# A change to a kernel

A Trainium2 kernel in raw Bass. Each change is traced through the code before it is run; then its result is given, and at the end why.

## The inputs

From the reference program:

~~~python
kernel_name = 'mk_vit_tower_cls_d1_tok_img256_r4_590122'
~~~

The reference program's inputs, by name, type and shape:

~~~text
x: float32 [16, 64, 56, 56]
cls_tok: float32 [1, 1, 64]
L0_tok_W1: float32 [576, 64]
L0_tok_b1: float32 [64]
L0_tok_W2: float32 [64, 576]
L0_tok_b2: float32 [576]
L0_tok_W3: float32 [576, 64]
L0_tok_b3: float32 [64]
L0_attn_w_norm1: float32 [64]
L0_attn_w_qkv: float32 [64, 192]
L0_attn_w_out: float32 [64, 64]
L0_attn_b_out: float32 [64]
L0_attn_w_norm2: float32 [64]
L0_ffn_router_w1: float32 [64, 32]
L0_ffn_router_b1: float32 [32]
L0_ffn_router_w2: float32 [32, 6]
L0_ffn_router_b2: float32 [6]
L0_ffn_expert_w1: float32 [6, 64, 64]
L0_ffn_expert_b1: float32 [6, 64]
L0_ffn_expert_w2: float32 [6, 64, 64]
L0_ffn_expert_b2: float32 [6, 64]
L0_ffn_expert_w3: float32 [6, 64, 64]
L0_ffn_expert_b3: float32 [6, 64]
~~~

## The kernel

This version passes the check below. Parts that the changes do not touch are left out, as marked.

~~~python
from contextlib import ExitStack
import numpy as np
import concourse.bass as bass
from concourse import mybir
F32 = mybir.dt.float32
F32R = mybir.dt.float32r
I32 = mybir.dt.int32
ALU = mybir.AluOpType
ACT = mybir.ActivationFunctionType
AX_X = mybir.AxisListType.X
B, C, H, W = 16, 64, 56, 56
HEADS, HD = 8, 8
E, RH = 6, 32
TOKENS = H * W + 1
P = 128
# ... lines 16 to 18 left out
N = ROWS * W
TILE, NT = 112, 4
PAIRS = B // 2
NCLS = PAIRS
UNITS = 9
XC_LEN = 9 * PW + W
XR_LEN = 7 * PW + W
EPS_LN, EPS_RMS, EPS_ATT = 1e-5, 1e-6, 1e-6
# ... lines 27 to 43 left out
def build(nc, xpad, pack, out):
    ctx = ExitStack()
    with ctx:
        def sb(name, shape, dt=F32):
            return ctx.enter_context(nc.sbuf_tensor(name, shape, dt))
        def sem(name):
            return ctx.enter_context(nc.semaphore(name))
        packed = sb("packed", [P, PACK_W])
        split_hi = sb("split_hi", [P, SPLIT_W], F32R)
        split_lo = sb("split_lo", [P, SPLIT_W], F32R)
# ... lines 54 to 60 stand in the diff
        def hi_of(name, a=0, b=None):
            lo, hi = COLS[name]
            return split_hi[:, lo + a:(hi if b is None else lo + b)]
        def lo_of(name, a=0, b=None):
            lo, hi = COLS[name]
            return split_lo[:, lo + a:(hi if b is None else lo + b)]
# ... lines 67 to 69 left out
        h1 = sb("h1", [P, N])
        h1s = [sb(f"h1s{m}", [P, N], F32R) for m in range(2)]
# ... lines 72 to 74 left out
        hn_new = sb("hn_new", [P, N])
        q_new = sb("q_new", [P, N])
# ... lines 77 to 85 stand in the diff
        ek1 = sb("ek1", [TILE, NT, P])
        k_tok = sb("k_tok", [TILE, NT, P])
        v_tok = sb("v_tok", [TILE, NT, P + 2])
        kv_sum = sb("kv_sum", [P, P + 2])
        kv_cls = sb("kv_cls", [P, P + 2])
        ring = [sb(f"ring_{n}", [P, CHUNKS * N]) for n in ("h", "hn", "q")]
        cur = [sb(f"cur_{n}", [P, N]) for n in ("h", "hn", "q")]
        cls_h = cst("cls")
        cls_hn = sb("cls_hn", [P, NCLS])
# ... lines 95 to 118 left out
        ys = [sb(f"ys{m}", [P, N], F32R) for m in range(2)]
# ... lines 120 to 122 left out
        g_logit, g_shift, g_exp, g_p, g_e1, g_o1, g_rest, g_e2, g_o2, g_a, g_b, g_sum = (
# ... lines 124 to 126 left out
        g_max, g_tot, g_inv, g_top, g_i1, g_top2, g_i2, g_dif, g_ed, g_one, g_r1, g_r2 = (
            sb(f"gs_{n}", [TILE, G])
            for n in ("max", "tot", "inv", "top", "i1", "top2", "i2", "dif", "ed", "one", "r1", "r2"))
        g_parts = sb("g_parts", [TILE, NT, 2, 2 * E], F32R)
        gates_c = sb("gates_c", [4 * E, N], F32R)
# ... lines 132 to 135 left out
        out_t = sb("out_t", [TILE, NT * P])
        ps = ctx.enter_context(nc.psum_tensor("ps", [P, 8, 512], F32))
        S0, S1, L0, L1, M0, F5, F6, F7 = range(8)
        KV = (F7, F5)
# ... lines 140 to 148 stand in the diff
                             "varb_done", "rxc_done", "router_done", "logit_done", "gt_done", "fh1_done",
                             "fgb_done", "fh2_done", "fw3_done", "outt_done"))
        (h1hi_set, th_set, h_set, sqa_set, eq_set, ek_set, v_set, attc_set, sqb_set, sqc_set, yhi_set, rh_set,
         gexp_set, ged_set, gatesc_set, f1_set, f2_set, outt_set) = (
# ... lines 153 to 161 stand in the diff
         ylo_set, gate_step, gh_set, res_set) = (
# ... lines 163 to 170 stand in the diff
            if unit == UNITS - 1:
                return xp[:, :].rearrange("p (r c) -> p r c", c=PW)[:, :, 0:W]
            m, img = unit // 2, unit % 2
            if m < 3:
                return xc[img][:, :].rearrange("p (r c) -> p r c", c=PW)[:, m:m + ROWS, 0:W]
            return xr[img][:, :].rearrange("p (r c) -> p r c", c=PW)[:, :, 0:W]
        def as_rows(ap):
            return ap.rearrange("p (r c) -> p r c", c=W)
        def bank(b, n=N, p0=0, p1=P):
            return ps[p0:p1, b, 0:n]
        def half(img):
            return slice(64 * img, 64 * img + 64)
        FULL, CLS = (NT, TILE), (1, NCLS)
# ... lines 184 to 274 left out
            sp.wait_ge(out_stored, 32 + 32 * last + 16)
# ... lines 276 to 289 stand in the diff
                else:
                    pe.wait_ge(th_set, UNITS * s + u - 1)
                b = S0 + u % 2
                if u == UNITS - 1:
# ... lines 294 to 299 left out
                mm.then_inc(s_done, 1)
            def w3(s, u):
                pe.wait_ge(gated_set, UNITS * s + u + 1)
# ... lines 303 to 315 left out
            def to_channels(b, src, geo):
                nt, tw = geo
                for k in range(nt):
                    mm = pe.transpose(bank(b)[:, k * tw:(k + 1) * tw], src[0:tw, k * P:(k + 1) * P],
                                      ident[0:tw, 0:tw])
                return mm
            def center_a(s, geo, h):
                n = geo[0] * geo[1]
                if s is not 0:
                    pe.wait_ge(h_set, s + 1)
                    pe.wait_ge(kvsum_set, s)
                pe.matmul(bank(L1, n), cst("center"), h[:, 0:n], start=True, stop=True).then_inc(ctr_done, 1)
# ... lines 328 to 341 stand in the diff
                if t is not None:
                    pe.wait_ge(y_set, t + 1)
                for k in range(nt):
                    at = 2 * P * (k % 2)
                    mm = pe.matmul(ps[0:tw, KV[k // 2], at:at + 2 * P], u_a[:, k * tw:(k + 1) * tw],
                                   wqkv_n[:, P:3 * P], start=True, stop=True)
                mm.then_inc(kv_done, 1)
            def kv_outer(s, geo):
                nt, tw = geo if geo is FULL else (1, 1)
                pe.wait_ge(kf_set, 2 * s + 2)
                pe.wait_ge(v_set, s + 1)
                pe.wait_ge(qf_set, s + 1)
# ... lines 354 to 356 left out
                mm.then_inc(kvp_done, 1)
# ... lines 358 to 373 left out
            def att_channels(t, f):
                pe.wait_ge(att_set, 2 * t + 2)
                if f is not None:
                    pe.wait_ge(outt_set, f)
                to_channels(F6, att, FULL).then_inc(attc_done, 1)
            def out_proj(t, geo):
                n = geo[0] * geo[1]
                pe.wait_ge(attc_set, t + 1)
                if geo is CLS:
                    pe.wait_ge(res_set, t - 1)
                pe.matmul(bank(M0, n), cst("wo"), att_c[:, 0:n], start=True, stop=True).then_inc(wo_done, 1)
# ... lines 385 to 387 left out
            def spread_b(t, geo):
                pe.wait_ge(rxb_set, t + 1)
                to_channels(F5, rx_b, geo).then_inc(rxb_done, 1)
# ... lines 391 to 413 left out
            def logits(t, geo):
                nt, tw = geo
                pe.wait_ge(rh_set, t + 1)
                for k in range(nt):
                    mm = pe.matmul(ps[0:tw, F7, 2 * E * k:2 * E * (k + 1)], rh[:, k * tw:(k + 1) * tw],
                                   cst("rw2")[0:2 * RH, :], start=True, stop=True)
                mm.then_inc(logit_done, 1)
            def gates_channels(t, geo):
                nt, tw = geo
                pe.wait_ge(gate_step, GATE_STEPS * (t + 1))
# ... lines 424 to 428 left out
            def expert_h1(t, geo, j):
                n = geo[0] * geo[1]
                ep, img = j // 2, j % 2
                if j > 0:
                    pe.wait_ge(f1_set, E * t + j)
                for w in (hi_of, lo_of):
                    mm = pe.matmul(bank(S0, n), w("ew1", ep * P, (ep + 1) * P), ys[img][:, 0:n],
                                   start=(w is hi_of), stop=(w is lo_of))
# ... lines 437 to 443 stand in the diff
            def expert_h2(t, geo, j):
                n = geo[0] * geo[1]
                ep = j // 2
                pe.wait_ge(f1_set, E * t + j + 1)
                if j > 0:
                    pe.wait_ge(f2_set, E * t + j)
                pe.matmul(bank(S1, n), cst("ew2", ep * P, (ep + 1) * P), f1[j % 2][:, 0:n],
# ... lines 451 to 459 stand in the diff
                n = geo[0] * geo[1]
                ep, img = j // 2, j % 2
                pe.wait_ge(gh_set, E * t + j + 1)
                pe.matmul(bank(M0, n, 64 * img, 64 * img + 64), cst("ew3", ep * C, (ep + 1) * C), gh[j % 3][:, 0:n],
                          start=False, stop=(j >= E - 2)).then_inc(fw3_done, 1)
            def out_tokens(t, geo):
                nt, tw = geo
                pe.wait_ge(res_set, t + 1)
                for k in range(nt):
                    mm = pe.transpose(ps[0:tw, F6, k * P:(k + 1) * P], res[:, k * tw:(k + 1) * tw], ident)
# ... lines 470 to 483 stand in the diff
                if b: spread_b(t, geo_t)
                if a: w2(s, 7); w2(s, 8)
                if x: gates_channels(f, geo_f)
# ... lines 487 to 507 stand in the diff
                if x: out_tokens(f, geo_f)
            pe.wait_ge(pack_loaded, 16)
            pe.wait_ge(setup_dve, SETUP_DVE)
            for s_, n_ in ((attn_done, 1), (w3_done, UNITS)):
                pe.sem_inc(s_, n_)
            prime_pe = [w1_done, wo_done, ms_done, rxb_done, ctrb_done, varb_done, rxc_done, router_done,
                        logit_done, gt_done, attc_done, outt_done]
            for s_ in prime_pe:
                pe.sem_inc(s_, 1)
            pe.sem_inc(s_done, UNITS)
            for s_ in (fh1_done, fgb_done, fh2_done, fw3_done):
# ... lines 519 to 525 stand in the diff
            with pe.Fori(0, CHUNKS) as c:
# ... lines 527 to 541 left out
            step(None, last + 1, last, CLS, FULL)
            step(None, None, last + 1, FULL, CLS)
        @block.scalar
        def _(act):
# ... lines 546 to 552 stand in the diff
                act.wait_ge(gated_set, UNITS * s + u - 2)
                act.activation(th[u % 3][:, :], bank(S0 + u % 2), ACT.Tanh, bias=b2_half[:, m:m + 1],
                               scale=0.5).then_inc(th_set, 1)
            def unfold_out(s):
                act.wait_ge(w3_done, UNITS * (s + 1))
                act.wait_ge(ring_stored, 48 * s)
# ... lines 559 to 566 stand in the diff
            def exp_q(s, geo):
                n = geo[0] * geo[1]
                act.wait_ge(q_done, s + 1)
                act.activation(eq[:, 0:n], bank(L1, n), ACT.Exp).then_inc(eq_set, 1)
            def exp_k(s, geo):
                nt, tw = geo
                act.wait_ge(kv_done, s + 1)
# ... lines 574 to 580 left out
                if nt == 1:
                    act.sem_inc(ek_set, 1)
            def att_copy(t):
                act.wait_ge(attc_done, t + 1)
                act.activation(att_c[:, :], bank(F6), ACT.Copy).then_inc(attc_set, 1)
# ... lines 586 to 599 left out
            def router_relu(t, geo):
                n = geo[0] * geo[1]
                act.wait_ge(router_done, t + 1)
                act.activation(rh[:, 0:n], ps[0:2 * RH, F7, 0:n], ACT.Relu,
                               bias=cst("rb1")[0:2 * RH]).then_inc(rh_set, 1)
# ... lines 605 to 617 left out
            def relu1(t, geo, j):
                n = geo[0] * geo[1]
                act.wait_ge(fh1_done, E * t + j + 1)
                act.wait_ge(fh2_done, E * t + j - 1)
                act.activation(f1[j % 2][:, 0:n], bank(S0, n), ACT.Relu,
                               bias=cst("eb1")[:, j // 2:j // 2 + 1]).then_inc(f1_set, 1)
            def relu2(t, geo, j):
                n = geo[0] * geo[1]
                act.wait_ge(fh2_done, E * t + j + 1)
                act.wait_ge(gh_set, E * t + j - 1)
                act.activation(f2[j % 2][:, 0:n], bank(S1, n), ACT.Relu,
                               bias=cst("eb2")[:, j // 2:j // 2 + 1]).then_inc(f2_set, 1)
            def out_copy(t, geo):
                nt, tw = geo
                act.wait_ge(outt_done, t + 1)
                act.wait_ge(out_stored, 32 * t)
# ... lines 634 to 643 stand in the diff
                    act.activation(att_c[:, 0:NCLS], cls_att[:, :], ACT.Copy).then_inc(attc_set, 1)
                if x: gate_exp(f, geo_f)
# ... lines 646 to 654 stand in the diff
                if x: relu1(f, geo_f, 0); relu1(f, geo_f, 1); relu2(f, geo_f, 0)
                if a: center_a(s, FULL)
# ... lines 657 to 667 stand in the diff
            act.activation(w3_half[:, :], cst("w3"), ACT.Copy, scale=0.5).then_inc(setup_act, 1)
# ... lines 669 to 674 stand in the diff
                act.sem_inc(s_, 1)
            act.sem_inc(yhi_set, 2)
            act.sem_inc(f1_set, E)
            act.sem_inc(f2_set, E)
# ... lines 679 to 695 left out
            step(None, last + 1, last, CLS, FULL)
            step(None, None, last + 1, FULL, CLS)
        @block.gpsimd
# ... lines 699 to 708 stand in the diff
                pool.wait_ge(h3_set, t)
                pool.tensor_tensor(sum_b[:, 0:n], h[:, 0:n], h2[:, 0:n], ALU.add).then_inc(sumb_set, 1)
            def rms_b_(t, geo):
                nt, tw = geo
                pool.wait_ge(msb_set, t + 1)
                power(rms_b, ms_b, 2 * nt, tw).then_inc(rmsb_set, 1)
            def rstd_b_(t, geo):
# ... lines 716 to 721 stand in the diff
                pool.wait_ge(sumb_set, f + 1)
                pool.wait_ge(res_set, f)
                pool.tensor_tensor(h3_ffn[:, 0:n], nrm_b[:, 0:n], sum_b[:, 0:n], ALU.add).then_inc(h3f_set, 1)
            def step(s, t, f, geo_t=FULL, geo_f=FULL, h=cur[0]):
                if f is not None:
                    keep_h3(f, geo_f)
                if t is not None:
                    if f is not None:
# ... lines 730 to 742 stand in the diff
            with pool.Fori(1, CHUNKS) as c:
# ... lines 744 to 752 left out
            step(None, last + 1, last, CLS, FULL, cls_h)
            step(None, None, last + 1, FULL, CLS)
        @block.vector
# ... lines 756 to 764 stand in the diff
                                      h1s[img][half(img), :].bitcast(F32), ALU.subtract).then_inc(h1lo_set, 1)
            def gate_pixels(s, u):
                dve.wait_ge(th_set, UNITS * s + u + 1)
                dve.wait_ge(w3_done, UNITS * s + u - 2)
                dve.scalar_tensor_tensor(as_rows(gated[u % 3][:, :]), as_rows(th[u % 3][:, :]), 1.0, x_view(u),
                                         ALU.add, ALU.mult).then_inc(gated_set, 1)
            def deviations_a(s, geo):
# ... lines 772 to 796 stand in the diff
                dve.tensor_scalar(eq1[:, 0:n], eq[:, 0:n], 1.0, None, ALU.min).then_inc(eq1_set, 1)
                dve.wait_ge(eq1_set, s + 1)
                dve.scalar_tensor_tensor(q[:, 0:n], bank(L1, n), 1.0, eq1[:, 0:n], ALU.add, ALU.max).then_inc(qf_set, 1)
            def elu_k(s, geo):
# ... lines 801 to 803 left out
                dve.tensor_scalar(ek1[0:tw, 0:nt, :], ek[0:tw, 0:nt, :], 1.0, None, ALU.min).then_inc(ek1_set, 1)
                dve.wait_ge(ek1_set, s + 1)
                for b in range((nt + 1) // 2):
                    k = min(2, nt - 2 * b)
                    src = ps[0:tw, KV[b], 0:2 * P * k].rearrange("p (k c) -> p k c", k=k)
                    dve.scalar_tensor_tensor(k_tok[0:tw, 2 * b:2 * b + k, :], src[:, :, 0:P], 1.0,
                                             ek1[0:tw, 2 * b:2 * b + k, :], ALU.add, ALU.max).then_inc(kf_set, 1)
                if nt == 1:
                    dve.sem_inc(kf_set, 1)
# ... lines 813 to 839 left out
            def attended(t):
                dve.wait_ge(attn_done, t + 1)
                wide = P + 2 * HEADS
# ... lines 843 to 867 left out
            def spread_b(t, geo):
                nt, tw = geo
                dve.wait_ge(rmsb_set, t + 1)
                spread_copy(rx_b[0:tw, 0:nt * P], rms_b[0:tw, 0:2 * nt], nt, tw, rxb_set)
            def block_out(t, geo, f):
                n = geo[0] * geo[1]
                dve.wait_ge(rxb_done, t + 1)
                if f is not None:
                    dve.wait_ge(h3f_set, f + 1)
                dve.scalar_tensor_tensor(nrm_b[:, 0:n], h2[:, 0:n], cst("norm2"), bank(F5, n), ALU.mult,
                                         ALU.mult).then_inc(nrm_set, 1)
                dve.wait_ge(nrm_set, t + 1)
                dve.wait_ge(sumb_set, t + 1)
                dve.tensor_tensor(h3[:, 0:n], nrm_b[:, 0:n], sum_b[:, 0:n], ALU.add).then_inc(h3_set, 1)
            def variance_b(t, geo):
                nt, tw = geo
                dve.wait_ge(varb_done, t + 1)
                dve.tensor_scalar(var_b[0:tw, 0:2 * nt], ps[0:tw, F5, 0:2 * nt], EPS_LN, None,
                                  ALU.add).then_inc(varb_set, 1)
            def spread_c(t, geo):
                nt, tw = geo
                dve.wait_ge(rstdb_set, t + 1)
                spread_copy(rx_c[0:tw, 0:nt * P], rstd_b[0:tw, 0:2 * nt], nt, tw, rxc_set)
            def normed_b(t, geo):
# ... lines 892 to 905 stand in the diff
                def flat(x):
                    return x[0:tw, 0:w]
                def grp(x):
                    return x[0:tw, 0:w].rearrange("p (g e) -> p g e", e=E)
                def one(x):
                    return x[0:tw, 0:g]
                def wide(x):
                    return x[0:tw, 0:g].unsqueeze(2).to_broadcast([tw, g, E])
                def after(k):
                    dve.wait_ge(gate_step, GATE_STEPS * t + k)
                if part == 0:
                    dve.wait_ge(logit_done, t + 1)
                    dve.tensor_tensor(flat(g_logit), ps[0:tw, F7, 0:w], cst("rb2")[0:tw, 0:w],
                                      ALU.add).then_inc(gate_step, 1)
                    after(1)
# ... lines 921 to 980 stand in the diff
                dve.wait_ge(fgb_done, E * t + j + 1)
                dve.wait_ge(fw3_done, E * t + j - 2)
                dve.tensor_tensor(gh[j % 3][:, 0:n], f2[j % 2][:, 0:n], bank(F6, n), ALU.mult).then_inc(gh_set, 1)
            def result(t, geo):
# ... lines 985 to 987 left out
                dve.wait_ge(h3f_set, t + 1)
# ... lines 989 to 1028 stand in the diff
            dve.tensor_copy(split_hi[:, :], packed[:, 0:SPLIT_W]).then_inc(setup_dve, 1)
            dve.wait_ge(setup_dve, 1)
            dve.tensor_tensor(split_lo[:, :], packed[:, 0:SPLIT_W], split_hi[:, :].bitcast(F32),
                              ALU.subtract).then_inc(setup_dve, 1)
            dve.tensor_scalar(wqkv_n[:, :], cst("wqkv"), cst("norm1"), None, ALU.mult).then_inc(setup_dve, 1)
            dve.memset(exponent[:, :], -0.5).then_inc(setup_dve, 1)
            dve.memset(v_tok[:, :, :], 1.0).then_inc(setup_dve, 1)
            dve.wait_ge(setup_act, 2)
            dve.sem_inc(setup_dve, 2)
            dve.sem_inc(gated_set, UNITS)
            for s_ in (den_set, den_set, zed_set, att_set, att_set, h2_set, msb_set, rxb_set, nrm_set, h3_set,
# ... lines 1040 to 1052 stand in the diff
            dve.wait_ge(kvsum_set, 1)
            dve.tensor_copy(kv_sum[:, :], kv_cls[:, :]).then_inc(setup_dve, 1)
# ... lines 1055 to 1073 left out
def kernel(**inputs):
# ... lines 1075 to 1088 left out
    w1, w2, w3 = a["L0_tok_W1"].reshape(C, 9, C), a["L0_tok_W2"].reshape(C, C, 9), a["L0_tok_W3"].reshape(C, 9, C)
# ... lines 1090 to 1101 left out
    for img in range(2):
# ... lines 1103 to 1121 left out
    for part in range(2):
        for img in range(2):
# ... lines 1124 to 1129 left out
    for img in range(2):
# ... lines 1131 to 1156 left out
~~~

## The check

Each version is built for the chip and then run in the instruction-level simulator with its race detector on. The run must end, and the outputs must be finite and agree with the reference within bounds. A version can fail by a data race, a semaphore race, a deadlock, NaN or inf, wrong values, a read of memory that it has not written, or a refusal by the build. The simulator fills memory that was never written with NaN and refuses most reads of bytes that still belong to an earlier tile.

## Change 1, to the kernel above

~~~diff
--- before.py
+++ after.py
@@ -54,7 +54,7 @@
         w3_half = sb("w3_half", [P, 4 * C + P])
         wqkv_n = sb("wqkv_n", [P, 3 * P])
         b2_half = sb("b2_half", [P, 5])
-        exponent = sb("exponent", [TILE, 4 * NT])
+        exponent = sb("exponent", [TILE, 2 * NT])
         def cst(name, a=0, b=None):
             lo, hi = COLS[name]
             return packed[:, lo + a:(hi if b is None else lo + b)]
@@ -77,9 +77,12 @@
         sq_a = sb("sq_a", [P, N])
         xc_a = sb("xc_a", [P, N])
         u_a = sb("u_a", [P, N])
-        var_a = sb("var_a", [TILE, 4 * NT])
-        rstd_a = sb("rstd_a", [TILE, 4 * NT])
-        rx_a = sb("rx_a", [TILE, 2, NT * P])
+        var_u = sb("var_u", [TILE, 2 * NT])
+        var_h = sb("var_h", [TILE, 2 * NT])
+        rstd_u = sb("rstd_u", [TILE, 2 * NT])
+        rstd_h = sb("rstd_h", [TILE, 2 * NT])
+        rx_u = sb("rx_u", [TILE, NT * P])
+        rx_h = sb("rx_h", [TILE, NT * P])
         eq = sb("eq", [P, N])
         eq1 = sb("eq1", [P, N])
         ek = sb("ek", [TILE, NT, P])
@@ -140,9 +143,10 @@
         pack_loaded, x_loaded, cur_loaded = sem("pack_loaded"), sem("x_loaded"), sem("cur_loaded")
         ring_stored, out_stored = sem("ring_stored"), sem("out_stored")
         setup_dve, setup_act = sem("setup_dve"), sem("setup_act")
-        (w1_done, s_done, w3_done, ctr_done, vara_done, rxa_done, q_done, kv_done, kvp_done, clsatt_done) = (
-            sem(n) for n in ("w1_done", "s_done", "w3_done", "ctr_done", "vara_done", "rxa_done", "q_done",
-                             "kv_done", "kvp_done", "clsatt_done"))
+        (w1_done, s_done, w3_done, ctr_done, vara_done, rxu_done, rxh_done, q_done, kv_done, kvp_done,
+         clsatt_done) = (
+            sem(n) for n in ("w1_done", "s_done", "w3_done", "ctr_done", "vara_done", "rxu_done", "rxh_done",
+                             "q_done", "kv_done", "kvp_done", "clsatt_done"))
         (attn_done, attc_done, wo_done, ms_done, rxb_done, ctrb_done, varb_done, rxc_done, router_done,
          logit_done, gt_done, fh1_done, fgb_done, fh2_done, fw3_done, outt_done) = (
             sem(n) for n in ("attn_done", "attc_done", "wo_done", "ms_done", "rxb_done", "ctrb_done",
@@ -153,9 +157,9 @@
             sem(n) for n in ("h1hi_set", "th_set", "h_set", "sqa_set", "eq_set", "ek_set", "v_set", "attc_set",
                              "sqb_set", "sqc_set", "yhi_set", "rh_set", "gexp_set", "ged_set", "gatesc_set",
                              "f1_set", "f2_set", "outt_set"))
-        (h1_set, h1lo_set, gated_set, xca_set, var_set, rxa_set, hn_set, u_set, eq1_set, qf_set, ek1_set, kf_set,
+        (h1_set, h1lo_set, gated_set, xca_set, var_set, rxu_set, rxh_set, hn_set, u_set, eq1_set, qf_set, ek1_set, kf_set,
          kvsum_set, kvm_set, clsden_set, clsatt_set) = (
-            sem(n) for n in ("h1_set", "h1lo_set", "gated_set", "xca_set", "var_set", "rxa_set", "hn_set", "u_set",
+            sem(n) for n in ("h1_set", "h1lo_set", "gated_set", "xca_set", "var_set", "rxu_set", "rxh_set", "hn_set", "u_set",
                              "eq1_set", "qf_set", "ek1_set", "kf_set", "kvsum_set", "kvm_set", "clsden_set",
                              "clsatt_set"))
         (den_set, zed_set, att_set, h2_set, msb_set, rxb_set, nrm_set, h3_set, xcb_set, varb_set, rxc_set, y_set,
@@ -163,8 +167,8 @@
             sem(n) for n in ("den_set", "zed_set", "att_set", "h2_set", "msb_set", "rxb_set", "nrm_set", "h3_set",
                              "xcb_set", "varb_set", "rxc_set", "y_set", "ylo_set", "gate_step", "gh_set",
                              "res_set"))
-        rstda_set, rmsb_set, rstdb_set, sumb_set, h3f_set = (
-            sem(n) for n in ("rstda_set", "rmsb_set", "rstdb_set", "sumb_set", "h3f_set"))
+        rstdu_set, rstdh_set, rmsb_set, rstdb_set, sumb_set, h3f_set = (
+            sem(n) for n in ("rstdu_set", "rstdh_set", "rmsb_set", "rstdb_set", "sumb_set", "h3f_set"))
         GATE_STEPS = 24
         SETUP_DVE = 7
         def x_view(unit):
@@ -276,14 +280,17 @@
         @block.tensor
         def _(pe):
             ident = cst("ident")
-            def w1(s):
-                pe.wait_ge(x_loaded, 144 * s)
-                for u in range(UNITS - 1):
+            def w1(s, part):
+                if part == 0:
+                    pe.wait_ge(x_loaded, 144 * s)
+                    pe.wait_ge(hn_set, s)
+                for u in range(4 * part, 4 * part + 4):
                     m, img = u // 2, u % 2
                     pe.matmul(as_rows(bank(L0, p0=64 * img, p1=64 * img + 64)), cst("w1", m * C, (m + 1) * C),
                               x_view(u), start=(m == 0), stop=False)
-                pe.matmul(as_rows(bank(L0)), cst("w1", 4 * C), x_view(UNITS - 1), start=False,
-                          stop=True).then_inc(w1_done, 1)
+                if part == 1:
+                    pe.matmul(as_rows(bank(L0)), cst("w1", 4 * C), x_view(UNITS - 1), start=False,
+                              stop=True).then_inc(w1_done, 1)
             def w2(s, u):
                 if u < 2:
                     pe.wait_ge(h1lo_set, 2 * s + 1 + u)
@@ -328,14 +335,16 @@
             def var_mean_a(s, geo):
                 pe.wait_ge(sqa_set, s + 1)
                 token_mean(L0, sq_a, geo, vara_done)
-            def spread_a(s, geo):
-                pe.wait_ge(rxa_set, 2 * s + 2)
-                to_channels(L1, rx_a[:, 0, :], geo)
-                to_channels(L0, rx_a[:, 1, :], geo).then_inc(rxa_done, 1)
+            def spread_u(s, geo):
+                pe.wait_ge(rxu_set, s + 1)
+                pe.wait_ge(xca_set, s + 1)
+                to_channels(L1, rx_u, geo).then_inc(rxu_done, 1)
+            def spread_hn(s, geo):
+                pe.wait_ge(rxh_set, s + 1)
+                to_channels(L0, rx_h, geo).then_inc(rxh_done, 1)
             def q_prod(s, geo):
                 n = geo[0] * geo[1]
                 pe.wait_ge(u_set, s + 1)
-                pe.wait_ge(hn_set, s + 1)
                 pe.matmul(bank(L1, n), wqkv_n[:, 0:P], u_a[:, 0:n], start=True, stop=True).then_inc(q_done, 1)
             def kv_prod(s, geo, t=None):
                 nt, tw = geo
@@ -437,7 +446,9 @@
                 mm.then_inc(fh1_done, 1)
             def expert_gate(t, geo, j):
                 n = geo[0] * geo[1]
-                if j > 0:
+                if j == 0:
+                    pe.wait_ge(gatesc_set, t + 1)
+                else:
                     pe.wait_ge(gh_set, E * t + j)
                 pe.matmul(bank(F6, n), hi_of("gate_sel", j * P, (j + 1) * P)[0:4 * E], gates_c[:, 0:n],
                           start=True, stop=True).then_inc(fgb_done, 1)
@@ -451,9 +462,8 @@
                           start=True, stop=True).then_inc(fh2_done, 1)
             def expert_bias(t, geo, tb):
                 n = geo[0] * geo[1]
-                pe.wait_ge(gatesc_set, t + 1)
                 if tb is not None:
-                    pe.wait_ge(sqc_set, tb + 1)
+                    pe.wait_ge(xcb_set, tb + 1)
                 pe.matmul(bank(M0, n), hi_of("eb3")[0:4 * E], gates_c[:, 0:n], start=True, stop=False)
                 pe.matmul(bank(M0, n), lo_of("eb3")[0:4 * E], gates_c[:, 0:n], start=False, stop=False)
             def expert_out(t, geo, j):
@@ -470,14 +480,15 @@
                 mm.then_inc(outt_done, 1)
             def step(s, t, f, geo_t=FULL, geo_f=FULL):
                 a, b, x = s is not None, t is not None, f is not None
-                if a: w1(s)
+                if a: w1(s, 0)
                 if b and geo_t is FULL: attention(t, s, f)
                 if x: router(f, geo_f, s)
+                if a: w1(s, 1)
+                if b and geo_t is FULL: att_channels(t, f)
+                if x: logits(f, geo_f)
                 if a: w2(s, 0); w2(s, 1)
-                if x: logits(f, geo_f)
-                if b and geo_t is FULL: att_channels(t, f)
+                if b: out_proj(t, geo_t)
                 if a: w2(s, 2); w3(s, 0); w3(s, 1)
-                if b: out_proj(t, geo_t)
                 if a: w2(s, 3); w2(s, 4); w3(s, 2); w3(s, 3)
                 if b: mean_sq_b(t, geo_t)
                 if a: w2(s, 5); w2(s, 6); w3(s, 4); w3(s, 5)
@@ -487,21 +498,24 @@
                 if a: w3(s, 6); w3(s, 7)
                 if b: center_b(t, geo_t)
                 if a: w3(s, 8)
-                if x: expert_h1(f, geo_f, 0); expert_bias(f, geo_f, t)
-                if x: expert_h1(f, geo_f, 1); expert_h2(f, geo_f, 0); expert_gate(f, geo_f, 0)
+                if x: expert_h1(f, geo_f, 0); expert_gate(f, geo_f, 0); expert_h1(f, geo_f, 1)
                 if a: center_a(s, FULL, h_new)
+                if x: expert_h2(f, geo_f, 0); expert_h1(f, geo_f, 2)
+                if a: var_mean_a(s, FULL)
                 if b: var_mean_b(t, geo_t)
-                if x: expert_h1(f, geo_f, 2); expert_h2(f, geo_f, 1)
-                if a: var_mean_a(s, FULL)
-                if x: expert_gate(f, geo_f, 1)
-                if x: expert_h1(f, geo_f, 3); expert_h2(f, geo_f, 2)
-                if x: expert_out(f, geo_f, 0); expert_out(f, geo_f, 1); expert_gate(f, geo_f, 2)
+                if x: expert_h2(f, geo_f, 1); expert_gate(f, geo_f, 1); expert_bias(f, geo_f, t)
+                if x: expert_h1(f, geo_f, 3)
+                if x: expert_out(f, geo_f, 0); expert_out(f, geo_f, 1)
+                if x: expert_h2(f, geo_f, 2); expert_gate(f, geo_f, 2)
+                if a: spread_u(s, FULL)
+                if x: expert_h1(f, geo_f, 4); expert_h2(f, geo_f, 3)
                 if b: spread_c(t, geo_t)
-                if a: spread_a(s, FULL)
-                if x: expert_h1(f, geo_f, 4); expert_h2(f, geo_f, 3); expert_gate(f, geo_f, 3)
-                if a: q_prod(s, FULL); kv_prod(s, FULL, t)
+                if x: expert_gate(f, geo_f, 3)
+                if a: q_prod(s, FULL)
                 if x: expert_h1(f, geo_f, 5); expert_h2(f, geo_f, 4)
+                if a: kv_prod(s, FULL, t)
                 if x: expert_out(f, geo_f, 2); expert_out(f, geo_f, 3); expert_gate(f, geo_f, 4)
+                if a: spread_hn(s, FULL)
                 if x: expert_h2(f, geo_f, 5); expert_gate(f, geo_f, 5)
                 if a: kv_outer(s, FULL)
                 if x: expert_out(f, geo_f, 4); expert_out(f, geo_f, 5)
@@ -519,7 +533,8 @@
                 pe.sem_inc(s_, E)
             center_a(0, CLS, cls_h)
             var_mean_a(0, CLS)
-            spread_a(0, CLS)
+            spread_u(0, CLS)
+            spread_hn(0, CLS)
             q_prod(0, CLS)
             kv_prod(0, CLS)
             kv_outer(0, CLS)
@@ -546,7 +561,11 @@
             def unfold_hidden(s):
                 act.wait_ge(w1_done, s + 1)
                 act.wait_ge(h1lo_set, 2 * s)
+                act.wait_ge(s_done, UNITS * s)
                 act.activation(h1[:, :], bank(L0), ACT.Relu, bias=cst("b1")).then_inc(h1_set, 1)
+                for img in range(2):
+                    act.activation(h1s[img][half(img), :], bank(L0, p0=64 * img, p1=64 * img + 64), ACT.Relu,
+                                   bias=cst("b1")[half(img)]).then_inc(h1hi_set, 1)
             def gate_tanh(s, u):
                 m = u // 2
                 act.wait_ge(s_done, UNITS * s + u + 1)
@@ -559,8 +578,8 @@
                 act.activation(h_new[:, :], bank(L0), ACT.Identity, bias=cst("b3")).then_inc(h_set, 1)
             def center_square(b, x, sq, geo, copied, squared):
                 n = geo[0] * geo[1]
+                act.activation(sq[:, 0:n], bank(b, n), ACT.Square).then_inc(squared, 1)
                 act.activation(x[:, 0:n], bank(b, n), ACT.Copy).then_inc(copied, 1)
-                act.activation(sq[:, 0:n], bank(b, n), ACT.Square).then_inc(squared, 1)
             def center_a(s, geo):
                 act.wait_ge(ctr_done, s + 1)
                 center_square(L1, xc_a, sq_a, geo, xca_set, sqa_set)
@@ -634,10 +653,10 @@
                 act.activation(out_t[0:tw, 0:nt * P], ps[0:tw, F6, 0:nt * P], ACT.Copy).then_inc(outt_set, 1)
             def step(s, t, f, geo_t=FULL, geo_f=FULL):
                 a, b, x = s is not None, t is not None, f is not None
+                if x: router_relu(f, geo_f)
+                if b and geo_t is FULL: att_copy(t)
                 if a: unfold_hidden(s)
-                if x: router_relu(f, geo_f)
                 if a: gate_tanh(s, 0); gate_tanh(s, 1)
-                if b and geo_t is FULL: att_copy(t)
                 if b and geo_t is CLS:
                     act.wait_ge(clsatt_set, PAIRS)
                     act.wait_ge(wo_done, t)
@@ -646,9 +665,9 @@
                 if a: gate_tanh(s, 2)
                 if b: square_b(t, geo_t)
                 if a: gate_tanh(s, 3); gate_tanh(s, 4); gate_tanh(s, 5)
+                if a: gate_tanh(s, 6)
                 if x: gate_exp_top(f, geo_f)
-                if a: gate_tanh(s, 6); gate_tanh(s, 7)
-                if a: gate_tanh(s, 8)
+                if a: gate_tanh(s, 7); gate_tanh(s, 8)
                 if x: gates_copy(f, geo_f)
                 if b: center_b(t, geo_t)
                 if a: unfold_out(s)
@@ -657,11 +676,12 @@
                 if x: relu1(f, geo_f, 2); relu2(f, geo_f, 1)
                 if x: relu1(f, geo_f, 3); relu2(f, geo_f, 2)
                 if x: relu1(f, geo_f, 4); relu2(f, geo_f, 3)
+                if x: relu1(f, geo_f, 5)
                 if a: exp_q(s, FULL)
-                if x: relu1(f, geo_f, 5)
+                if x: relu2(f, geo_f, 4)
                 if a: exp_k(s, FULL)
-                if x: relu2(f, geo_f, 4); relu2(f, geo_f, 5)
                 if b: y_hi(t, geo_t, f)
+                if x: relu2(f, geo_f, 5)
                 if x: out_copy(f, geo_f)
             act.wait_ge(pack_loaded, 16)
             act.activation(b2_half[:, :], cst("b2"), ACT.Copy, scale=0.5).then_inc(setup_act, 1)
@@ -669,6 +689,7 @@
             act.wait_ge(setup_act, 2)
             act.sem_inc(th_set, UNITS)
             act.sem_inc(h1_set, 1)
+            act.sem_inc(h1hi_set, 2)
             act.sem_inc(xcb_set, 1)
             act.sem_inc(h_set, 1)
             for s_ in (attc_set, sqb_set, sqc_set, rh_set, gexp_set, ged_set, gatesc_set, outt_set):
@@ -699,10 +720,14 @@
         def _(pool):
             def power(dst, src, n, tw):
                 return pool.tensor_tensor(dst[0:tw, 0:n], src[0:tw, 0:n], exponent[0:tw, 0:n], ALU.pow)
-            def rstd_a_(s, geo):
+            def rstd_u_(s, geo):
+                nt, tw = geo
+                pool.wait_ge(var_set, 2 * s + 1)
+                power(rstd_u, var_u, 2 * nt, tw).then_inc(rstdu_set, 1)
+            def rstd_h_(s, geo):
                 nt, tw = geo
                 pool.wait_ge(var_set, 2 * s + 2)
-                power(rstd_a, var_a, 4 * nt, tw).then_inc(rstda_set, 1)
+                power(rstd_h, var_h, 2 * nt, tw).then_inc(rstdh_set, 1)
             def sum_b_(t, geo, h):
                 n = geo[0] * geo[1]
                 pool.wait_ge(h2_set, t + 1)
@@ -716,6 +741,17 @@
                 nt, tw = geo
                 pool.wait_ge(varb_set, t + 1)
                 power(rstd_b, var_b, 2 * nt, tw).then_inc(rstdb_set, 1)
+            def y_lo(t, s, geo):
+                n = geo[0] * geo[1]
+                pool.wait_ge(rstdb_set, t + 1)
+                if s is not None:
+                    pool.wait_ge(rstdh_set, s + 1)
+                pool.wait_ge(y_set, t + 1)
+                for img in range(2):
+                    pool.wait_ge(yhi_set, 2 * t + 1 + img)
+                    pool.tensor_tensor(ys[img][half(1 - img), 0:n], y[half(img), 0:n],
+                                       ys[img][half(img), 0:n].bitcast(F32), ALU.subtract).then_inc(ylo_set, 1)
+                    pool.wait_ge(ylo_set, 2 * t + 1 + img)
             def keep_h3(f, geo):
                 n = geo[0] * geo[1]
                 pool.wait_ge(nrm_set, f + 1)
@@ -730,13 +766,20 @@
                         pool.wait_ge(h3f_set, f + 1)
                     sum_b_(t, geo_t, h)
                     rms_b_(t, geo_t)
+                if s is not None:
+                    rstd_u_(s, FULL)
+                if t is not None:
                     rstd_b_(t, geo_t)
                 if s is not None:
-                    rstd_a_(s, FULL)
+                    rstd_h_(s, FULL)
+                if t is not None:
+                    y_lo(t, s, geo_t)
             pool.wait_ge(setup_dve, SETUP_DVE)
             for s_ in (sumb_set, rmsb_set, rstdb_set, h3f_set):
                 pool.sem_inc(s_, 1)
-            rstd_a_(0, CLS)
+            pool.sem_inc(ylo_set, 2)
+            rstd_u_(0, CLS)
+            rstd_h_(0, CLS)
             with pool.Fori(0, CHUNKS) as c:
                 step(c + 1, None, None)
             step(CHUNKS + 1, 1, None)
@@ -756,9 +799,6 @@
         def _(dve):
             def unfold_hidden(s):
                 dve.wait_ge(h1_set, s + 1)
-                dve.wait_ge(s_done, UNITS * s)
-                for img in range(2):
-                    dve.tensor_copy(h1s[img][half(img), :], h1[half(img), :]).then_inc(h1hi_set, 1)
                 for img in range(2):
                     dve.wait_ge(h1hi_set, 2 * s + 1 + img)
                     dve.tensor_tensor(h1s[img][half(1 - img), :], h1[half(img), :],
@@ -772,25 +812,31 @@
                 nt, tw = geo
                 n = 2 * nt
                 dve.wait_ge(vara_done, s + 1)
-                dve.tensor_scalar(var_a[0:tw, 0:n], ps[0:tw, L0, 0:n], EPS_LN, None, ALU.add).then_inc(var_set, 1)
-                dve.tensor_scalar(var_a[0:tw, n:2 * n], ps[0:tw, L0, 0:n], 1.0 + EPS_RMS, EPS_LN * EPS_RMS,
+                dve.tensor_scalar(var_u[0:tw, 0:n], ps[0:tw, L0, 0:n], 1.0 + EPS_RMS, EPS_LN * EPS_RMS,
                                   ALU.mult, ALU.add).then_inc(var_set, 1)
+                dve.tensor_scalar(var_h[0:tw, 0:n], ps[0:tw, L0, 0:n], EPS_LN, None, ALU.add).then_inc(var_set, 1)
             def spread_copy(dst, src, nt, tw, done):
                 return dve.tensor_copy(dst.rearrange("p (g c) -> p g c", c=C),
                                        src.unsqueeze(2).to_broadcast([tw, 2 * nt, C])).then_inc(done, 1)
-            def spread_a(s, geo):
-                nt, tw = geo
-                dve.wait_ge(rstda_set, s + 1)
-                for k in range(2):
-                    spread_copy(rx_a[0:tw, k, 0:nt * P], rstd_a[0:tw, 2 * nt * k:2 * nt * (k + 1)], nt, tw, rxa_set)
-            def normed_a(s, geo, hn):
-                n = geo[0] * geo[1]
-                dve.wait_ge(rxa_done, s + 1)
+            def spread_u(s, geo):
+                nt, tw = geo
+                dve.wait_ge(rstdu_set, s + 1)
+                spread_copy(rx_u[0:tw, 0:nt * P], rstd_u[0:tw, 0:2 * nt], nt, tw, rxu_set)
+            def spread_hn(s, geo):
+                nt, tw = geo
+                dve.wait_ge(rstdh_set, s + 1)
+                spread_copy(rx_h[0:tw, 0:nt * P], rstd_h[0:tw, 0:2 * nt], nt, tw, rxh_set)
+            def normed_u(s, geo):
+                n = geo[0] * geo[1]
+                dve.wait_ge(rxu_done, s + 1)
                 dve.wait_ge(xca_set, s + 1)
+                dve.tensor_tensor(u_a[:, 0:n], xc_a[:, 0:n], bank(L1, n), ALU.mult).then_inc(u_set, 1)
+            def normed_hn(s, geo, hn):
+                n = geo[0] * geo[1]
+                dve.wait_ge(rxh_done, s + 1)
                 if s is not 0:
                     dve.wait_ge(ring_stored, 48 * s)
-                dve.tensor_tensor(hn[:, 0:n], xc_a[:, 0:n], bank(L1, n), ALU.mult).then_inc(hn_set, 1)
-                dve.tensor_tensor(u_a[:, 0:n], xc_a[:, 0:n], bank(L0, n), ALU.mult).then_inc(u_set, 1)
+                dve.tensor_tensor(hn[:, 0:n], xc_a[:, 0:n], bank(L0, n), ALU.mult).then_inc(hn_set, 1)
             def elu_q(s, geo, q):
                 n = geo[0] * geo[1]
                 dve.wait_ge(eq_set, s + 1)
@@ -892,14 +938,8 @@
                 n = geo[0] * geo[1]
                 dve.wait_ge(rxc_done, t + 1)
                 dve.wait_ge(xcb_set, t + 1)
+                dve.wait_ge(ylo_set, 2 * t)
                 dve.tensor_tensor(y[:, 0:n], xc_b[:, 0:n], bank(F5, n), ALU.mult).then_inc(y_set, 1)
-            def normed_b_lo(t, geo):
-                n = geo[0] * geo[1]
-                dve.wait_ge(y_set, t + 1)
-                for img in range(2):
-                    dve.wait_ge(yhi_set, 2 * t + 1 + img)
-                    dve.tensor_tensor(ys[img][half(1 - img), 0:n], y[half(img), 0:n],
-                                      ys[img][half(img), 0:n].bitcast(F32), ALU.subtract).then_inc(ylo_set, 1)
             def gates_part(t, geo, part):
                 nt, tw = geo
                 g, w = 2 * nt, 2 * nt * E
@@ -921,60 +961,63 @@
                     dve.tensor_reduce(one(g_max), grp(g_logit), AX_X, ALU.max).then_inc(gate_step, 1)
                     after(2)
                     dve.tensor_tensor(grp(g_shift), grp(g_logit), wide(g_max), ALU.subtract).then_inc(gate_step, 1)
-                    return
                 if part == 1:
                     dve.wait_ge(gexp_set, t + 1)
                     dve.tensor_reduce(one(g_tot), grp(g_exp), AX_X, ALU.add).then_inc(gate_step, 1)
                     after(4)
                     dve.reciprocal(one(g_inv), one(g_tot)).then_inc(gate_step, 1)
+                if part == 2:
                     after(5)
                     dve.tensor_tensor(grp(g_p), grp(g_exp), wide(g_inv), ALU.mult).then_inc(gate_step, 1)
                     after(6)
                     dve.tensor_reduce(one(g_top), grp(g_p), AX_X, ALU.max).then_inc(gate_step, 1)
-                    return
-                if part == 2:
+                if part == 3:
                     after(7)
                     dve.tensor_tensor(grp(g_e1), grp(g_p), wide(g_top), ALU.is_equal).then_inc(gate_step, 1)
                     after(8)
                     dve.tensor_tensor(flat(g_w1), flat(g_e1), cst("order")[0:tw, 0:w], ALU.mult).then_inc(gate_step, 1)
+                if part == 4:
                     after(9)
                     dve.tensor_reduce(one(g_i1), grp(g_w1), AX_X, ALU.max).then_inc(gate_step, 1)
                     after(10)
                     dve.tensor_tensor(grp(g_o1), grp(g_w1), wide(g_i1), ALU.is_equal).then_inc(gate_step, 1)
+                if part == 5:
                     after(11)
                     dve.scalar_tensor_tensor(flat(g_rest), flat(g_o1), -4.0, flat(g_p), ALU.mult,
                                              ALU.add).then_inc(gate_step, 1)
-                    return
-                if part == 3:
                     after(12)
                     dve.tensor_reduce(one(g_top2), grp(g_rest), AX_X, ALU.max).then_inc(gate_step, 1)
+                if part == 6:
                     after(13)
                     dve.tensor_tensor(grp(g_e2), grp(g_rest), wide(g_top2), ALU.is_equal).then_inc(gate_step, 1)
                     dve.tensor_tensor(one(g_dif), one(g_top2), one(g_top), ALU.subtract).then_inc(gate_step, 1)
                     after(14)
                     dve.tensor_tensor(flat(g_w2), flat(g_e2), cst("order")[0:tw, 0:w], ALU.mult).then_inc(gate_step, 1)
+                if part == 7:
                     after(16)
                     dve.tensor_reduce(one(g_i2), grp(g_w2), AX_X, ALU.max).then_inc(gate_step, 1)
                     after(17)
                     dve.tensor_tensor(grp(g_o2), grp(g_w2), wide(g_i2), ALU.is_equal).then_inc(gate_step, 1)
-                    return
-                dve.wait_ge(ged_set, t + 1)
-                dve.tensor_scalar(one(g_one), one(g_ed), 1.0, None, ALU.add).then_inc(gate_step, 1)
-                after(19)
-                dve.reciprocal(one(g_r1), one(g_one)).then_inc(gate_step, 1)
-                after(20)
-                dve.tensor_tensor(one(g_r2), one(g_r1), one(g_ed), ALU.mult)
-                dve.tensor_tensor(grp(g_a), grp(g_o1), wide(g_r1), ALU.mult).then_inc(gate_step, 1)
-                after(21)
-                dve.tensor_tensor(grp(g_b), grp(g_o2), wide(g_r2), ALU.mult).then_inc(gate_step, 1)
-                after(22)
-                dve.tensor_tensor(flat(g_sum), flat(g_a), flat(g_b), ALU.add)
-                by_tile = g_sum[0:tw, 0:w].rearrange("p (n e) -> p n e", n=nt)
-                dve.tensor_tensor(g_parts[0:tw, 0:nt, 0, :], g_a[0:tw, 0:w].rearrange("p (n e) -> p n e", n=nt),
-                                  g_b[0:tw, 0:w].rearrange("p (n e) -> p n e", n=nt), ALU.add).then_inc(gate_step, 1)
-                after(23)
-                dve.tensor_tensor(g_parts[0:tw, 0:nt, 1, :], by_tile, g_parts[0:tw, 0:nt, 0, :].bitcast(F32),
-                                  ALU.subtract).then_inc(gate_step, 1)
+                if part == 8:
+                    dve.wait_ge(ged_set, t + 1)
+                    dve.tensor_scalar(one(g_one), one(g_ed), 1.0, None, ALU.add).then_inc(gate_step, 1)
+                    after(19)
+                    dve.reciprocal(one(g_r1), one(g_one)).then_inc(gate_step, 1)
+                if part == 9:
+                    after(20)
+                    dve.tensor_tensor(one(g_r2), one(g_r1), one(g_ed), ALU.mult)
+                    dve.tensor_tensor(grp(g_a), grp(g_o1), wide(g_r1), ALU.mult).then_inc(gate_step, 1)
+                    after(21)
+                    dve.tensor_tensor(grp(g_b), grp(g_o2), wide(g_r2), ALU.mult).then_inc(gate_step, 1)
+                if part == 10:
+                    after(22)
+                    dve.tensor_tensor(flat(g_sum), flat(g_a), flat(g_b), ALU.add)
+                    by_tile = g_sum[0:tw, 0:w].rearrange("p (n e) -> p n e", n=nt)
+                    dve.tensor_tensor(g_parts[0:tw, 0:nt, 0, :], g_a[0:tw, 0:w].rearrange("p (n e) -> p n e", n=nt),
+                                      g_b[0:tw, 0:w].rearrange("p (n e) -> p n e", n=nt), ALU.add).then_inc(gate_step, 1)
+                    after(23)
+                    dve.tensor_tensor(g_parts[0:tw, 0:nt, 1, :], by_tile, g_parts[0:tw, 0:nt, 0, :].bitcast(F32),
+                                      ALU.subtract).then_inc(gate_step, 1)
             def gate_hidden(t, geo, j):
                 n = geo[0] * geo[1]
                 dve.wait_ge(f2_set, E * t + j + 1)
@@ -989,40 +1032,48 @@
                 dve.tensor_tensor(res[:, 0:n], h3_ffn[:, 0:n], bank(M0, n), ALU.add).then_inc(res_set, 1)
             def step(s, t, f, geo_t=FULL, geo_f=FULL, hn=cur[1]):
                 a, b, x = s is not None, t is not None, f is not None
+                if b and geo_t is FULL: attended(t)
                 if a: unfold_hidden(s)
-                if b and geo_t is FULL: attended(t)
+                if x: gates_part(f, geo_f, 0)
                 if a: gate_pixels(s, 0)
-                if x: gates_part(f, geo_f, 0)
+                if x: gates_part(f, geo_f, 1)
                 if a: gate_pixels(s, 1)
-                if x: gates_part(f, geo_f, 1)
-                if a: gate_pixels(s, 2)
                 if b: residual(t, geo_t, hn)
                 if x: gates_part(f, geo_f, 2)
+                if a: gate_pixels(s, 2)
+                if x: gates_part(f, geo_f, 3)
                 if a: gate_pixels(s, 3)
+                if x: gates_part(f, geo_f, 4)
                 if b: mean_sq_b(t, geo_t)
-                if x: gates_part(f, geo_f, 3)
-                if a: gate_pixels(s, 4); gate_pixels(s, 5)
-                if x: gates_part(f, geo_f, 4)
+                if a: gate_pixels(s, 4)
+                if x: gates_part(f, geo_f, 5)
+                if a: gate_pixels(s, 5)
+                if x: gates_part(f, geo_f, 6)
+                if x: gates_part(f, geo_f, 7)
+                if b: spread_b(t, geo_t)
                 if a: gate_pixels(s, 6)
-                if b: spread_b(t, geo_t)
+                if x: gates_part(f, geo_f, 8)
                 if a: gate_pixels(s, 7)
+                if x: gates_part(f, geo_f, 9)
                 if b: block_out(t, geo_t, f)
+                if x: gates_part(f, geo_f, 10)
                 if a: gate_pixels(s, 8)
+                if a: deviations_a(s, FULL)
                 if b: variance_b(t, geo_t)
                 if x: gate_hidden(f, geo_f, 0)
-                if a: deviations_a(s, FULL)
                 if x: gate_hidden(f, geo_f, 1)
+                if a: spread_u(s, FULL)
+                if x: gate_hidden(f, geo_f, 2)
                 if b: spread_c(t, geo_t)
-                if x: gate_hidden(f, geo_f, 2)
-                if a: spread_a(s, FULL)
+                if a: normed_u(s, FULL)
+                if x: gate_hidden(f, geo_f, 3)
                 if b: normed_b(t, geo_t)
-                if x: gate_hidden(f, geo_f, 3)
-                if a: normed_a(s, FULL, hn_new)
+                if a: spread_hn(s, FULL)
                 if x: gate_hidden(f, geo_f, 4)
                 if a: elu_q(s, FULL, q_new)
+                if a: normed_hn(s, FULL, hn_new)
                 if a: elu_k(s, FULL)
                 if x: gate_hidden(f, geo_f, 5)
-                if b: normed_b_lo(t, geo_t)
                 if a: sum_kv(s)
                 if x: result(f, geo_f)
             dve.wait_ge(pack_loaded, 16)
@@ -1040,13 +1091,13 @@
                        varb_set, rxc_set, y_set, res_set):
                 dve.sem_inc(s_, 1)
             dve.sem_inc(h1lo_set, 2)
-            dve.sem_inc(h1hi_set, 2)
-            dve.sem_inc(ylo_set, 2)
             dve.sem_inc(gate_step, GATE_STEPS)
             dve.sem_inc(gh_set, E)
             deviations_a(0, CLS)
-            spread_a(0, CLS)
-            normed_a(0, CLS, cls_hn)
+            spread_u(0, CLS)
+            normed_u(0, CLS)
+            spread_hn(0, CLS)
+            normed_hn(0, CLS, cls_hn)
             elu_q(0, CLS, cls_q)
             elu_k(0, CLS)
             sum_kv(0)
~~~

### Trace

1. Hunks in order.
- `exponent` shrinks to 2*NT. `var_a/rstd_a/rx_a` split into `_u` and `_h` tensors. New semaphores `rxu/rxh_done`, `rxu/rxh_set`, `rstdu/rstdh_set`.
- PE: `w1` in two parts with an added `hn_set` wait. `spread_u` writes L1, `spread_hn` writes L0. `q_prod` loses its `hn_set` wait. The `gatesc_set` wait moves to `expert_gate`, and `expert_bias` waits `xcb_set`. The step order changes.
- ACT: `unfold_hidden` also writes `h1s` and increments `h1hi_set`. `center_square` does Square first. Order and primes change.
- Pool: split powers, new `y_lo`, `ylo_set` primed here.
- DVE: split spreads and norms, `ylo_set` wait in `normed_b`, eleven gate parts, new order.

2. L0 at the start of a step. `normed_hn` reads L0 last. `w1(s, 0)` waits `hn_set` >= s. The CLS trip (s=0) gives 1, so s=1 waits 1, s=2 waits 2. Each `normed_hn` increments once. Units 0..3 give m=0,1 and 4..7 give m=2,3. `start` is true only at m=0, and the interposed router and attention code does not restart L0's group in the printed lines (F7 for the router, from `router_relu`). The attention body is left out.

3. `h1s`. Removed from DVE: `s_done` >= 9s. ACT now waits it, plus `h1lo_set` >= 2s, before writing `h1`, then both high halves. DVE's low-half write waits `h1_set` and `h1hi_set` 2s+1+img, so the old readers (w2 of s-1) are ordered through ACT. Primes: `h1hi_set` 2, first increments make 3 and 4, and s=1 waits 3 and 4. Does w3 overwrite L0 while ACT still reads for img 1? `w2(s,1)` waits `h1lo_set` 2s+2, which follows `h1hi_set` 2s+2, and it precedes `w3(s,0)`. Both forms apply the same Relu and bias, so `h1` minus high part is the same residue.

4. L1 and `xc_a`. Square signals `sqa_set` before Copy has read L1. Can `spread_u` overwrite L1 under the Copy? It waits `xca_set` s+1. `normed_u` then reads L1, and `q_prod` waits `u_set`. `hn` no longer reads L1, so the lost `hn_set` wait covers nothing there. `xc_a` is rewritten by ACT after `ctr_done`, which follows PE's `hn_set` wait in `w1`. For center_b the roles are the same: `expert_bias` writes M0 after `xcb_set` tb+1, the later of the two reads. Prime 1, t=1 makes 2.

5. L0 inside the variance path. `deviations_a` reads it twice, `var_u` at count 2s+1, `var_h` at 2s+2. `spread_hn` rewrites L0 after `rxh_set`, after `rstdh_set`, after `var_set` 2s+2. With s=0: 1 and 2; s=1: 3 and 4. The formulas match: `1.0 + EPS_RMS` goes to `u`, and plain `EPS_LN` to `hn`. `rx_u` columns 0:nt*P are written before `to_channels` reads them. All powers use 2*nt <= 8 columns, which is `exponent`'s new width. Reuse of `rx_u` follows the earlier `rxu_done`, and reuse of `rx_h` the earlier `rxh_done`.

6. `q_new`. `elu_q` now precedes `normed_hn`, which holds DVE's `ring_stored` 48*s wait. Is `q_new` rewritten during its store? ACT `unfold_out(s)` waits `ring_stored` 48*s, then `h_set`. PE `center_a` waits it, and the chain through `ctr_done`, `u_set`, `q_done` and `eq_set` reaches `elu_q`. That orders it. The storing waits on SP are left out.

7. Pool `y_lo`. Inputs `y[half(img)]` and `ys[img][half(img)]` share start partitions, and the output is the other half, in SBUF, F32R. Pool may touch SBUF. The Trainium skill's GPSIMD reference says core k owns its 16 partitions for ordinary compute. It does not say that an output may or may not start at another partition. This is the legality risk. No PSUM operand is present.

8. `y_lo` ordering. It waits `y_set` t+1 and `yhi_set` 2t+1+img. The low half of `ys` is read by PE for the earlier chunk. ACT's `y_hi` stands after `relu1(f, 5)`, which waits `fh1_done` 6(f+1), so all readers in expert_h1 are done. `normed_b` rewrites `y` after `ylo_set` >= 2t: prime 2 plus 2(t-1) is exactly 2t, so both low subtractions, and the high reads before them, have ended. Only Pool increments the semaphore now.

9. Deadlock, first half of a middle step. PE: w1 part 0, attention, router, w1 part 1, att_channels (needs DVE `attended`, now first), logits (needs `router_relu`, now first on ACT). ACT `att_copy` follows, then `unfold_hidden`, tanh 0 and 1, gate_exp. DVE part 0 precedes pixels 0, and part 1 waits for gate_exp, which stands after tanh 1 on ACT and needs part 0. `out_proj` needs `attc_set` and precedes w2(2), so `residual` can run after pixels 1, and `square_b` follows tanh 2. Part 6 precedes part 8. ACT's `gate_exp_top` stands after tanh 6, whose gate is `gated_set` +4, and pixels 3 already gave that. `gates_channels` needs part 10, which sits after `block_out`; that needs `rxb_done`, issued earlier, and `keep_h3`, first on Pool. Pixels 7 needs w2(7), issued before gates_channels. No cycle.

10. Second half. h1(0), gate(0), h1(1), center_a, h2(0), h1(2): these need relu1(0) and relu1(1). ACT `relu2(0)` needs h2(0), and ACT `center_a` then frees var_mean_a. DVE takes deviations, variance_b, hidden 0 and 1, spread_u. PE's h2(2) and gate(2) need `f2_set` 2 and `gh_set` 2 only, so spread_u follows. Hidden 2 needs relu2(2) and gate 2, both ahead of spread_c. `normed_u` then frees q_prod. kv_prod needs `y_set`, after hidden 3, whose gate(3) precedes q_prod. Gate(4) needs hidden 3. `spread_hn` needs only DVE's copy after `normed_b`. Hidden 4 needs `relu2(4)`, after exp_q and h2(4), issued before kv_prod, and gate 4. `exp_k` needs kv_prod. Hidden 5 needs `relu2(5)` after y_hi, with h2(5) and gate(5) ahead of kv_outer, whose `kf_set` comes from `elu_k`, before hidden 5. It closes.

11. Gate step numbers. Increments give shift 3, top 7, rest 12, top2 13, e2 14, dif 15, w2 16, o2 18, r1 20, a 21, b 22, parts 23 and 24: equal to GATE_STEPS. The old `return`s are replaced by exclusive `if part ==` blocks, with parts 0 to 10 all called. `expert_gate` j=0 waits `gatesc_set` t+1 before `expert_bias`, so both reads of `gates_c` are covered.

12. Weighing. No fault follows from the printed lines. The riskiest new access is Pool's write into the opposite half of `ys`. It is ordered after PE's reads of the earlier chunk by `pool.wait_ge(yhi_set, 2 * t + 1 + img)`, and `dve.wait_ge(ylo_set, 2 * t)` holds the next rewrite of `y` behind it; its partition shift stays unsupported either way. The SP waits and attention's banks are unseen. The forecast is a pass.

Verdict before the run: it passes the check (chance of passing: 77 in 100).

### Result

The version passed the check.

## Why change 1 passed

A near version failed with a data race:

~~~text
RaceCondition: Single-core race (core 0)
WRITE(gates_c) without proper synchronization with prior op READ(gates_c) which is PE instruction #586, but this WRITE is only synchronized with PE instructions through #579.
Prior Instruction I-1202 :  PE Matmult out=[dt.float32@ps_set+3072:[[4096, 128], [1, 448]]] in=[dt.float32r@gates_c_set:[[448, 24], [1, 448]], dt.float32r@split_hi_set+1408:[[2304, 24], [1, 128]]] start_tensor_calc=True stop_tensor_calc=True tile_size=(32, 128) tile_position=(0, 0)  update:S[fgb_done]++1
[cut]
~~~

From that version to this one:

~~~diff
--- before.py
+++ after.py
@@ -447,5 +447,7 @@
             def expert_gate(t, geo, j):
                 n = geo[0] * geo[1]
-                if j > 0:
+                if j == 0:
+                    pe.wait_ge(gatesc_set, t + 1)
+                else:
                     pe.wait_ge(gh_set, E * t + j)
                 pe.matmul(bank(F6, n), hi_of("gate_sel", j * P, (j + 1) * P)[0:4 * E], gates_c[:, 0:n],
@@ -461,5 +463,4 @@
             def expert_bias(t, geo, tb):
                 n = geo[0] * geo[1]
-                pe.wait_ge(gatesc_set, t + 1)
                 if tb is not None:
                     pe.wait_ge(xcb_set, tb + 1)
~~~

The weakest place is the first read of `gates_c`. The new PE order issues `expert_gate(f, geo_f, 0)` well before `expert_bias(f, geo_f, t)`. A `gatesc_set` wait left in `expert_bias` would come too late. The version holds because j = 0 executes `pe.wait_ge(gatesc_set, t + 1)`. Later gates and both bias matmuls follow that wait on PE.

The near version had no wait at j = 0 and kept it in `expert_bias`. Its message names a READ of `gates_c` by a PE matmul, #586, which updates `fgb_done` and writes at offset 3072. That is 6 × 512, bank F6, so an `expert_gate` matmul over 448 columns. The WRITE is ordered with PE only through #579. The writer is likely ACT's `gates_copy`, and #579 likely belongs to `gates_channels`; the body of `gates_copy` and the increment of `gt_done` are left out. j = 0 is likely, as it is the gate that had no wait.

The rule comes from the message and the code: a consumer on another engine must be ordered after the producer before its first read, by a wait for the producer's semaphore, as here, or by another order such as a chain of waits that follows it. Before change 1, `expert_bias` preceded gate 0 and its wait protected both. A stale read on the chip is likely, not run.

The trace in hindsight. Step 11 decided it: "`expert_gate` j=0 waits `gatesc_set` t+1 before `expert_bias`". One slip, in step 10: "h2(2) and gate(2) need `f2_set` 2 and `gh_set` 2 only". `expert_h2` also waits `f1_set` E*t + j + 1, which is 6t + 3 at j = 2; ACT issues relu1(2) before relu2(1), so no cycle arises. The gate count recounts to 24. Steps 2 and 6 rest partly on left-out attention, router and SP lines. The result settles that the builder and simulator accept Pool's write into the opposite half of `ys` (step 7) and that no deadlock or reported race occurs under the check. The chip's treatment of that shift is not run.

To carry over. When a consumer is moved ahead of another consumer of the same buffer on one queue, check that the wait for the producer stands before whichever read is now first.
